# Causal attention with layer norms and a top-two mixture of experts

A Trainium2 kernel in raw Bass, and a series of changes to it. Each change is traced through the code, then its result is given.

The tensor engine works through eight batches in two halves of the heads, filling PSUM banks that the scalar and vector engines empty, and each batch ends with a normalized `x1` saved to `x1_dram` and router logits. The logits are then normalized over rows and columns for `ITERS` rounds, two experts are chosen per token, and gpsimd scatters the token rows into expert slots in `xs_dram`. The 72 slot tiles pass through turn, up, turn and down steps shared by the tensor, scalar and vector engines, and gpsimd scatters their results into `ys_dram`. A last loop adds the two expert rows of each token to `x1_all`, normalizes the sum and stores it. Every order between engines comes from an explicit semaphore count: `consts_ready` for the constants, `prep_taken` and `out_taken` for the banks, `yo_ready` and `yo_sent` for the scatters.

## The inputs

The reference program's inputs, by name, type and shape:

~~~text
L0_attn_x: float32 [8, 512, 256]
L0_attn_Wk: float32 [256, 256]
L0_attn_Wq: float32 [256, 256]
L0_attn_Wv: float32 [256, 256]
L0_attn_Wo: float32 [256, 256]
L0_attn_bo: float32 [256]
L0_attn_kln_g: float32 [16]
L0_attn_kln_b: float32 [16]
L0_attn_qln_g: float32 [16]
L0_attn_qln_b: float32 [16]
L0_ffn_router_w: float32 [8, 256]
L0_ffn_router_b: float32 [8]
L0_ffn_temperature: float32 [1]
L0_ffn_wg: float32 [8, 256, 512]
L0_ffn_wp: float32 [8, 256, 512]
L0_ffn_wo: float32 [8, 512, 256]
~~~

## The kernel

This version passes the check below. Parts that the changes do not touch are left out, as marked.

~~~python
from contextlib import ExitStack
import concourse.bass as bass
from concourse import mybir
P = 128
NB, T, EMB = 8, 512, 256
H, D = 16, 16
E, FF, K = 8, 512, 2
TT = T // P
NT = NB * TT
EC = EMB // P
FC = FF // P
HH = H // 2
PAIRS = HH // 2
SW = 64
EPS = 1e-5
QK_SCALE = EMB ** -0.25
MASKED = -1e30
SLOT_TILES = NB * T * K // P + E
SLOTS = SLOT_TILES * P
XW = EMB + 1
ITERS = 3
ALU = mybir.AluOpType
ACT = mybir.ActivationFunctionType
AX = mybir.AxisListType.X
F32 = mybir.dt.float32
F32R = mybir.dt.float32r
BF16 = mybir.dt.bfloat16
I32 = mybir.dt.int32
U32 = mybir.dt.uint32
MAXB = 6
STEPS_HALF = TT + 2 * PAIRS + MAXB * PAIRS
STEPS_BATCH = EC + 2 * STEPS_HALF
OUT_HALF = PAIRS + 1
OUT_BATCH = 2 * OUT_HALF + 2 + EC + 1
PIECES = 6 * PAIRS
def at_least(engine, semaphore, value):
    if not isinstance(value, int) or value > 0:
        engine.wait_ge(semaphore, value)
class Chain:
    def __init__(self, engine, semaphore, count):
        self.engine, self.semaphore, self.count = engine, semaphore, count
    def __call__(self, instruction):
        self.count += 1
        instruction.then_inc(self.semaphore, 1)
        self.engine.wait_ge(self.semaphore, self.count)
def layer(nc, x, Wk, Wq, Wv, Wo, bo, kln_g, kln_b, qln_g, qln_b, router_w, router_b,
          temperature, wg, wp, wo, out):
    x_tiles = x.rearrange("b (t p) e -> b p t e", p=P)
    out_tiles = out.rearrange("b (t p) e -> (b t) p e", p=P)
    x1_dram = nc.dram_tensor("x1_dram", [NB, P, TT, EMB], F32, kind="Internal").ap()
    xs_dram = nc.dram_tensor("xs_dram", [SLOTS, XW], F32, kind="Internal").ap()
    ys_dram = nc.dram_tensor("ys_dram", [NB * T * K + SLOTS, EMB], F32, kind="Internal").ap()
    with ExitStack() as ctx:
        def sb(name, shape, dt=F32, where=ctx):
            return where.enter_context(nc.sbuf_tensor(name, shape, dt))
        def bank(name, shape=(P, 512), dt=F32, where=ctx):
            return where.enter_context(nc.psum_tensor(name, list(shape), dt))
        def sem(name):
            return ctx.enter_context(nc.semaphore(name))
        experts = sb("experts", [P, 2, E * EC * FF])
        wg_sb = experts[:, 0, :].rearrange("p (e n) -> p e n", e=E)
        wp_sb = experts[:, 1, :].rearrange("p (e n) -> p e n", e=E)
        flat = experts[:, :, :].rearrange("p a n -> p (a n)")
        w_rows = flat[:, 2 * E * EC * FF - 8 * EMB:].rearrange("p (i c e) -> p i c e", i=4, c=2)
        empty_slots = flat[:, 0:SLOT_TILES // 2 * XW].rearrange("p (t w) -> p t w", w=XW)
        ident = sb("ident", [P, P])
        ident_b = sb("ident_b", [P, P], BF16)
        ones = sb("ones", [P, P])
        ones_b = sb("ones_b", [P, P], BF16)
        before_b = sb("before_b", [P, P], BF16)
        mask_ij = sb("mask_ij", [P, P], BF16)
        mask_ji = sb("mask_ji", [P, P], BF16)
        eps_col = sb("eps_col", [P, 1])
        eps4_col = sb("eps4_col", [P, 1])
        logits = sb("logits", [P, TT, NB, E])
        rb_row = sb("rb_row", [P, E])
        temp_col = sb("temp_col", [P, 1])
        inv_temp = sb("inv_temp", [P, 1])
        att_mem = ExitStack()
        a = lambda name, shape, dt=F32: sb(name, shape, dt, att_mem)
        w_qkvT = a("w_qkvT", [P, EC, 2, 3, P])
        w_oT = a("w_oT", [P, EC, EMB])
        w_mean = a("w_mean", [P, 2, EC, H])
# ... lines 84 to 211 left out
        y_ln_ready = sem("y_ln_ready")
        y_seed_ready = sem("y_seed_ready")
        y_newton = sem("y_newton")
        x1_ready = sem("x1_ready")
        x1_saved = sem("x1_saved")
        route_v = sem("route_v")
        route_a = sem("route_a")
        route_p = sem("route_p")
        rows_max = sem("rows_max")
        wait_passed = sem("wait_passed")
        send_passed = sem("send_passed")
        choice_ready = sem("choice_ready")
        iotas_ready = sem("iotas_ready")
        x1_loaded = sem("x1_loaded")
        scattered = [sem(f"scattered{k}") for k in range(K)]
        rows_named = sem("rows_named")
        slots_ready = sem("slots_ready")
        tiles_ready = sem("tiles_ready")
        xg_loaded = [sem(f"xg_loaded{i}") for i in range(2)]
        xg_turned = sem("xg_turned")
# ... lines 232 to 250 left out
        PARAMS = 11
# ... lines 252 to 271 left out
        def all_batches(engine, *stages):
            project, turn, maxima = stages[2:5]
            project(0, 0)
            turn(0, 0)
            for p in range(PAIRS):
                maxima(0, 0, p)
            batch(0, True, *stages)
            with engine.Fori(1, NB - 1) as b:
                batch(b, True, *stages)
            batch(NB - 1, False, *stages)
        def prep_step(b, half, step):
            i = step if half == 0 else EC + STEPS_HALF + step
            return STEPS_BATCH * b + i, i % 2, STEPS_BATCH // 2 * b + i // 2
        def at_project(b, half, t):
            return prep_step(b, half, (EC if half == 0 else 0) + t)
        def at_turn(b, half, qk, p):
            return prep_step(b, half, (EC if half == 0 else 0) + TT + (1 - qk) * PAIRS + p)
        def at_maxima(b, half, p, i):
            return prep_step(b, half, (EC if half == 0 else 0) + TT + 2 * PAIRS + MAXB * p + i)
        def routed(i, k):
            return 1 + 7 * i + k
        MAX_REGIONS = [[(0, 3, 0)], [(1, 3, 0)], [(0, 2, 0), (0, 0, 384)], [(1, 2, 0), (1, 0, 384)],
                       [(0, 1, 0)], [(1, 1, 0)]]
        ST_REGIONS = [[(0, 0, 0)], [(1, 0, 0)], [(0, 1, 0), (0, 3, 384)], [(1, 1, 0), (1, 3, 384)],
                      [(0, 2, 0)], [(1, 2, 0)]]
        WIDTH = [512, 512, 512, 512, 256, 256]
        PLACE = {(h, j): (i, c) for i, regions in enumerate(ST_REGIONS) for h, j, c in regions}
        def prep_done(engine, step):
            _, k, uses = step
            engine.wait_ge(prep_taken[k], uses + 1)
        block = ctx.enter_context(nc.Block())
        @block.sync
        def _(sp):
# ... lines 305 to 310 left out
            for to, row in rows:
                sp.dma_start(to, row.partition_broadcast(P)).then_inc(inputs_loaded, 16)
            sp.dma_start(temp_col[:, :], temperature.partition_broadcast(P)).then_inc(inputs_loaded, 16)
            sp.dma_start(x_res[:, :, :], x_tiles[0]).then_inc(res_loaded, 16)
# ... lines 315 to 318 left out
            def load_x(b):
                sp.wait_ge(prep_full, STEPS_BATCH * (b - 1) + EC)
                sp.dma_start(x_in[:, :, :], x_tiles[bass.ds(b, 1)].rearrange("o p t e -> (o p) t e")).then_inc(
                    x_loaded, 16)
            def batch_io(b, last):
                if not last:
                    sp.wait_ge(out_taken, OUT_BATCH * b + 2 * OUT_HALF + 2)
                    sp.dma_start(x_res[:, :, :], x_tiles[bass.ds(b + 1, 1)].rearrange(
                        "o p t e -> (o p) t e")).then_inc(res_loaded, 16)
                sp.wait_ge(x1_ready, TT * (b + 1))
                sp.dma_start(x1_dram[bass.ds(b, 1)].rearrange("o p t e -> (o p) t e"), x1[:, :, :]).then_inc(
                    x1_saved, 16)
# ... lines 331 to 346 left out
            def load_slots(i, par):
                t = 2 * i + par
                sp.dma_start(xg[par][:, :], xs_dram[bass.ds(t * P, P), :]).then_inc(xg_loaded[par], 16)
# ... lines 350 to 355 left out
            for par in range(2):
                sp.wait_ge(yo_sent[par], 16 * (SLOT_TILES // 2))
            y_rows = ys_dram[0:NB * T * K, :].rearrange("(t p k) e -> t p k e", p=P, k=K)
            def load_two(g, j):
                sp.dma_start(y_two[j][:, :, :], y_rows[bass.ds(4 * g + j, 1)].rearrange(
                    "o p k e -> (o p) k e")).then_inc(yt_loaded[j], 16)
            def store(g, j):
                sp.wait_ge(comb_ready, 4 * g + j + 1)
                sp.dma_start(out_tiles[bass.ds(4 * g + j, 1)].rearrange("o p e -> (o p) e"),
                             acc[j][:, :]).then_inc(stored[j], 16)
            for j in range(4):
                load_two(0, j)
            with sp.Fori(0, NT // 4 - 1) as g:
                for j in range(4):
                    sp.wait_ge(comb_b, 4 * g + j + 1)
# ... lines 371 to 376 left out
                sp.wait_ge(stored[j], 16 * (NT // 4))
        @block.gpsimd
        def _(pool):
            pool.memset(ident[:, :], 0.0).then_inc(consts_ready, 1)
            pool.memset(ones[:, :], 1.0).then_inc(consts_ready, 1)
            pool.memset(ones_b[:, :], 1.0).then_inc(consts_ready, 1)
            pool.memset(mask_ij[:, :], 0.0).then_inc(consts_ready, 1)
            pool.memset(mask_ji[:, :], 0.0).then_inc(consts_ready, 1)
            pool.memset(eps_col[:, :], EPS).then_inc(consts_ready, 1)
            pool.memset(eps4_col[:, :], EPS / 4).then_inc(consts_ready, 1)
            pool.wait_ge(consts_ready, 7)
            pool.affine_select(out=ident[:, :], in_=ident[:, :], compare_op=ALU.not_equal, fill=1.0, base=0,
                               pattern=[[-1, P]], channel_multiplier=1).then_inc(consts_ready, 1)
            pool.affine_select(out=mask_ij[:, :], in_=mask_ij[:, :], compare_op=ALU.is_ge, fill=MASKED, base=0,
                               pattern=[[-1, P]], channel_multiplier=1).then_inc(consts_ready, 1)
            pool.affine_select(out=mask_ji[:, :], in_=mask_ji[:, :], compare_op=ALU.is_ge, fill=MASKED, base=0,
                               pattern=[[1, P]], channel_multiplier=-1).then_inc(consts_ready, 1)
            pool.affine_select(out=before_b[:, :], in_=ones_b[:, :], compare_op=ALU.is_gt, fill=0.0, base=0,
                               pattern=[[1, P]], channel_multiplier=-1).then_inc(consts_ready, 1)
            pool.wait_ge(consts_ready, 8)
            pool.tensor_copy(ident_b[:, :], ident[:, :]).then_inc(consts_ready, 1)
            for i in range(2):
                pool.memset(stack[i][:, :, :, :, 32:48].bitcast(F32), 0.0).then_inc(consts_ready, 1)
                pool.memset(v_aug[i][:, :, :, D:D + 1], 1.0).then_inc(consts_ready, 1)
            pool.wait_ge(consts_ready, 16)
            for i in range(2):
                pool.memset(stack[i][:, :, 1, :, 32:34].bitcast(F32), 1.0).then_inc(consts_ready, 1)
            def project(b, half):
                u = 2 * b + half
                pool.wait_ge(raw_ready, TT * (u + 1))
                at_least(pool, low_ready, 2 * u)
                pool.tensor_tensor(squares[:, :, :], raw[:, :, :], raw[:, :, :], ALU.mult).then_inc(squares_ready, 1)
                pool.memset(stack[half][:, :, 0, :, 32:34].bitcast(F32), 0.0).then_inc(max_cleared, 1)
                pool.wait_ge(normed_ready, u + 1)
                n4 = normed[:, :, :].rearrange("p t (s n) -> p (t s) n", n=D)
                for s in range(2):
                    v = normed[:, :, s * P:(s + 1) * P].rearrange("p t (h d) -> p t h d", d=D)
                    g = gains[:, s:s + 1, :].unsqueeze(2).broadcast_to([P, TT, HH, D])
                    pool.tensor_tensor(v, v, g, ALU.mult).then_inc(gained, 1)
                pool.wait_ge(gained, 2 * (u + 1))
                for s in range(2):
                    v = normed[:, :, s * P:(s + 1) * P].rearrange("p t (h d) -> p t h d", d=D)
                    g = shifts[:, s:s + 1, :].unsqueeze(2).broadcast_to([P, TT, HH, D])
                    pool.tensor_tensor(v, v, g, ALU.add).then_inc(shifted, 1)
            def nothing(*_):
                pass
            def finish_half(b, half):
                if half == 0:
                    pool.wait_ge(res_loaded, 16 * (b + 1))
                    pool.tensor_tensor(x_res[:, :, :], x_res[:, :, :],
                                       bo_row[:, :].unsqueeze(1).broadcast_to([P, TT, EMB]), ALU.add).then_inc(
                        res_ready, 1)
            pool.wait_ge(w_ready, 3)
# ... lines 430 to 439 left out
            pool.iota(expert_iota[:, :], [[1, E]], base=0, channel_multiplier=0,
                      allow_small_or_imprecise_dtypes=True).then_inc(iotas_ready, 1)
            pool.iota(tile_iota[:, :], [[1, SLOT_TILES]], base=0, channel_multiplier=0,
                      allow_small_or_imprecise_dtypes=True).then_inc(iotas_ready, 1)
            pool.iota(result_row[:, :].bitcast(I32), [[K * P, NT]], base=0, channel_multiplier=K).then_inc(
# ... lines 445 to 447 left out
            for k in range(K):
                pool.wait_ge(rows_named, k + 1)
                if k == 0:
                    pool.wait_ge(slots_ready, 1)
                for t in range(NT):
                    pool.indirect_dma_start(xs_dram, bass.IndirectOffsetOnAxis(slot_u[:, k, t % TT * NB + t // TT:t % TT * NB + t // TT + 1], 0),
                                            x1_all[:, t, :], None).then_inc(scattered[k], 16)
            with pool.Fori(0, SLOT_TILES // 2) as i:
                for par in range(2):
                    pool.wait_ge(yo_ready, 2 * (2 * i + par + 1))
                    pool.sem_inc(send_passed, 1)
                    pool.indirect_dma_start(ys_dram, bass.IndirectOffsetOnAxis(y_at[par][:, 0:1], 0),
                                            y_out[par][:, :], None).then_inc(yo_sent[par], 16)
        @block.scalar
        def _(act):
            act.preload_act_table_set("natural_log_exp_and_others")
            def scores(b, half, p):
                u = 2 * b + half
                act.wait_ge(out_full, OUT_BATCH * b + OUT_HALF * half + p + 1)
                act.copy(qT[half][:, p, :], out_bank[:, :]).then_inc(out_taken, 1)
                for i in range(6):
                    idx = 6 * p + i
                    if i == 0:
                        at_least(act, pv_done, PAIRS * u + p - 1)
                    act.wait_ge(st_full, PIECES * u + idx + 1)
                    act.activation(probsT[p % 2][:, i, 0:WIDTH[i]], st_bank[idx % 4][:, 0:WIDTH[i]], ACT.Exp).then_inc(st_taken[idx % 4], 1)
            def project(b, half):
                u = 2 * b + half
                if half == 0:
                    for c in range(EC):
                        n, k, _ = prep_step(b, 0, c)
                        act.wait_ge(prep_full, n + 1)
                        act.copy(xT[:, c, :], prep_bank[k][:, :]).then_inc(prep_taken[k], 1)
                at_least(act, normed_ready, u)
                for t in range(TT):
                    n, k, _ = at_project(b, half, t)
                    act.wait_ge(prep_full, n + 1)
                    act.copy(raw[:, t, :], prep_bank[k][:, 0:2 * P]).then_inc(raw_ready, 1)
                    act.copy(v_aug[half][:, t, :, 0:D],
                             prep_bank[k][:, 2 * P:3 * P].rearrange("p (h d) -> p h d", d=D)).then_inc(
                        prep_taken[k], 1)
                act.wait_ge(ssum_ready, u + 1)
                act.activation(nt[0][:, :, :], ssum[:, :, :], ACT.Ln, bias=eps_col[:, :],
                               scale=1.0 / D).then_inc(ln_ready, 1)
                act.wait_ge(ln_ready, u + 1)
                act.activation(nt[1][:, :, :], nt[0][:, :, :], ACT.Exp, scale=-0.5).then_inc(seed_ready, 1)
            def turn(b, half):
                u = 2 * b + half
                act.wait_ge(high_ready, u + 1)
                act.copy(stack[half][:, :, 0, :, 48:64], stack[half][:, :, 0, :, 0:D].bitcast(F32)).then_inc(
                    again_ready, 1)
                act.copy(stack[half][:, :, 1, :, 16:32], stack[half][:, :, 1, :, 0:D].bitcast(F32)).then_inc(
                    again_ready, 1)
                for p in range(PAIRS):
                    n, k, _ = at_turn(b, half, 1, p)
                    act.wait_ge(prep_full, n + 1)
                    act.copy(kT[half][:, p, :], prep_bank[k][:, :]).then_inc(prep_taken[k], 1)
            def nothing(*_):
                pass
            def finish_half(b, half):
                act.wait_ge(out_full, OUT_BATCH * b + OUT_HALF * half + PAIRS + 1)
                act.copy(headsT[:, half, :], out_bank[:, :]).then_inc(out_taken, 1)
            def finish_batch(b):
                act.wait_ge(y_mv_ready, TT * (b + 1))
                act.activation(yn[0][:, :], y_mv[:, :, 1], ACT.Ln, bias=eps_col[:, :]).then_inc(y_ln_ready, 1)
                act.wait_ge(y_ln_ready, b + 1)
                act.activation(yn[1][:, :], yn[0][:, :], ACT.Exp, scale=-0.5).then_inc(y_seed_ready, 1)
                for c in range(EC):
                    act.wait_ge(out_full, OUT_BATCH * b + 2 * OUT_HALF + 2 + c + 1)
                    act.copy(x1T[:, c, :], out_bank[:, :]).then_inc(out_taken, 1)
            act.wait_ge(consts_ready, 18)
            all_batches(act, scores, nothing, project, turn, nothing, finish_half, finish_batch)
            for i in range(ITERS):
                act.wait_ge(route_v, routed(i, 1))
                act.activation(exps[:, :, :], logits[:, :, :, :].rearrange("p t b e -> p (t b) e"),
                               ACT.Exp).then_inc(route_a, 1)
                act.wait_ge(route_v, routed(i, 2))
                act.activation(row_b[:, :], row_a[:, :], ACT.Ln).then_inc(route_a, 1)
                act.wait_ge(route_v, routed(i, 4))
                act.activation(col_exps[:, :], st_bank[0][0:NB * E, :], ACT.Exp, bias=col_nmax[:, :],
                               accum_out=col_sum[:, :]).then_inc(route_a, 1)
                act.wait_ge(route_a, 4 * i + 3)
                act.activation(col_ln[:, :], col_sum[:, :], ACT.Ln).then_inc(route_a, 1)
            act.wait_ge(route_v, routed(ITERS, 0))
            act.activation(gates[:, :, :], logits[:, :, :, :].rearrange("p t b e -> p (t b) e"),
                           ACT.Exp).then_inc(route_a, 1)
            def tile(i, par):
                t = 2 * i + par
                act.wait_ge(xg_turned, t + 1)
                act.copy(xgT[par][:, :, :], x_bank[:, 0:EMB].rearrange("p (c n) -> p c n", c=EC)).then_inc(
                    xgT_ready, 1)
                act.wait_ge(gp_full, t + 1)
                act.activation(gate_act[par][:, :], g_bank[:, :], ACT.Relu).then_inc(relu_ready, 1)
                act.wait_ge(hid_turned, t + 1)
                act.copy(hidT[par][:, :, :], h_bank[:, :].rearrange("p (c n) -> p c n", c=FC)).then_inc(
                    hidT_ready, 1)
            with act.Fori(0, SLOT_TILES // 2) as i:
                tile(i, 0)
                tile(i, 1)
            with act.Fori(0, NT // 4) as g:
                act.wait_ge(comb_mv, 4 * (g + 1))
                act.activation(zn[0][:, :], z_mv[:, :, 1], ACT.Ln, bias=eps4_col[:, :]).then_inc(comb_ln, 1)
                act.wait_ge(comb_ln, g + 1)
                act.activation(zn[1][:, :], zn[0][:, :], ACT.Exp, scale=-0.5).then_inc(comb_seed, 1)
        @block.vector
        def _(dve):
            def rsqrt_newton(seed, half_v, t2, t3, to, var, scale, chain, count, ready, at, eps=EPS):
                dve.tensor_scalar(half_v, var, -0.5 * scale, -0.5 * eps, ALU.mult, ALU.add).then_inc(chain, 1)
                dve.wait_ge(ready, at)
                dve.wait_ge(chain, count + 1)
                dve.tensor_tensor(t2, half_v, seed, ALU.mult).then_inc(chain, 1)
                dve.wait_ge(chain, count + 2)
                dve.tensor_tensor(t3, t2, seed, ALU.mult).then_inc(chain, 1)
                dve.wait_ge(chain, count + 3)
                dve.scalar_tensor_tensor(out=to, in0=t3, scalar=1.5, in1=seed, op0=ALU.add,
                                         op1=ALU.mult).then_inc(chain, 1)
                dve.wait_ge(chain, count + 4)
            dve.wait_ge(inputs_loaded, 16 * 12)
            dve.tensor_scalar(gains[:, :, :], gains[:, :, :], QK_SCALE, None, ALU.mult).then_inc(w_ready, 1)
            dve.tensor_scalar(shifts[:, :, :], shifts[:, :, :], QK_SCALE, None, ALU.mult).then_inc(w_ready, 1)
            dve.tensor_scalar(inv_temp[:, :], temp_col[:, :], 0.1, None, ALU.max).then_inc(w_ready, 1)
            dve.wait_ge(w_ready, 3)
            dve.reciprocal(inv_temp[:, :], inv_temp[:, :]).then_inc(w_ready, 1)
# ... lines 571 to 583 left out
            for i in range(2):
                for c in range(EC):
                    dve.tensor_reduce(w_mean[:, i, c, :], w_qkvT[:, c, :, i, :].rearrange(
                        "p h (g d) -> p h g d", d=D), AX, ALU.add).then_inc(w_mean_done, 1)
            dve.wait_ge(w_mean_done, 4)
            for i in range(2):
                for c in range(EC):
                    for h in range(2):
                        v = w_qkvT[:, c, h, i, :].rearrange("p (g d) -> p g d", d=D)
                        m = w_mean[:, i, c, h * HH:(h + 1) * HH].unsqueeze(2).broadcast_to([P, HH, D])
                        dve.scalar_tensor_tensor(out=v, in0=m, scalar=-1.0 / D, in1=v, op0=ALU.mult,
                                                 op1=ALU.add).then_inc(w_ready, 1)
            def values(b, half, p):
                u = 2 * b + half
                if p % 2 == 0:
                    return
                g = p // 2
                o = pv_bank[:, 0:TT * 4 * (D + 1)].rearrange("p (t h d) -> p t h d", t=TT, h=4)
                dve.wait_ge(pv_done, PAIRS * u + p + 1)
                dve.reciprocal(recip[:, :, :], o[:, :, :, D]).then_inc(recip_ready, 1)
                dve.wait_ge(recip_ready, 2 * u + g + 1)
                dve.tensor_tensor(heads[:, :, g * 4 * D:(g + 1) * 4 * D].rearrange("p t (h d) -> p t h d", h=4),
                                  o[:, :, :, 0:D], recip[:, :, :].unsqueeze(3).broadcast_to([P, TT, 4, D]),
                                  ALU.mult).then_inc(heads_ready, 1)
            def project(b, half):
                u = 2 * b + half
                dve.wait_ge(squares_ready, u + 1)
                dve.tensor_reduce(ssum[:, :, :], squares[:, :, :].rearrange("p t (h d) -> p t h d", d=D), AX,
                                  ALU.add).then_inc(ssum_ready, 1)
                dve.wait_ge(ssum_ready, u + 1)
                rsqrt_newton(nt[1][:, :, :], nt[2][:, :, :], nt[3][:, :, :], nt[4][:, :, :], rstd[:, :, :],
                             ssum[:, :, :], 1.0 / D, newton, 4 * u, seed_ready, u + 1)
                dve.tensor_tensor(normed[:, :, :].rearrange("p t (h d) -> p t h d", d=D),
                                  raw[:, :, :].rearrange("p t (h d) -> p t h d", d=D),
                                  rstd[:, :, :].unsqueeze(3).broadcast_to([P, TT, 2 * HH, D]),
                                  ALU.mult).then_inc(normed_ready, 1)
            def turn(b, half):
                u = 2 * b + half
# ... lines 622 to 653 left out
            def nothing(*_):
                pass
            def finish_batch(b):
                dve.wait_ge(res_ready, b + 1)
                for i in range(2):
                    dve.wait_ge(out_full, OUT_BATCH * b + 2 * OUT_HALF + i + 1)
                    dve.tensor_tensor(y[:, 2 * i:2 * i + 2, :], out_bank[:, :].rearrange("p (t e) -> p t e", t=2),
                                      x_res[:, 2 * i:2 * i + 2, :], ALU.add).then_inc(
                        out_taken, 1)
                dve.wait_ge(out_taken, OUT_BATCH * b + 2 * OUT_HALF + 2)
                for t in range(TT):
                    dve.bn_stats(y_stats[:, t, :], y[:, t, :]).then_inc(y_stats_ready, 1)
                dve.wait_ge(y_stats_ready, TT * (b + 1))
                dve.sem_inc(wait_passed, 1)
                for t in range(TT):
                    dve.bn_aggr(y_mv[:, t, :], y_stats[:, t, :]).then_inc(y_mv_ready, 1)
                dve.wait_ge(y_mv_ready, TT * (b + 1))
                rsqrt_newton(yn[1][:, :], yn[2][:, :], yn[3][:, :], yn[4][:, :], y_rstd[:, :], y_mv[:, :, 1], 1.0,
                             y_newton, 4 * b, y_seed_ready, b + 1)
                at_least(dve, x1_saved, 16 * b)
                for t in range(TT):
                    dve.tensor_scalar(x1[:, t, :], y[:, t, :], y_mv[:, t, 0:1], y_rstd[:, t:t + 1], ALU.subtract,
                                      ALU.mult).then_inc(x1_ready, 1)
                dve.wait_ge(out_full, OUT_BATCH * (b + 1))
                dve.tensor_tensor(logits[:, :, bass.ds(b, 1), :].rearrange("p t o e -> p (t o) e"),
                                  out_bank[:, 0:TT * E].rearrange("p (t e) -> p t e", e=E),
                                  rb_row[:, :].unsqueeze(1).broadcast_to([P, TT, E]), ALU.add).then_inc(
                    out_taken, 1)
            all_batches(dve, nothing, values, project, turn, maxima, nothing, finish_batch)
            lg = logits[:, :, :, :].rearrange("p t b e -> p (t b) e")
            dve.wait_ge(out_taken, OUT_BATCH * NB)
            dve.tensor_scalar(lg, lg, inv_temp[:, 0:1], None, ALU.mult).then_inc(route_v, 1)
            for i in range(ITERS):
                dve.wait_ge(route_v, routed(i, 0))
# ... lines 688 to 691 left out
                dve.wait_ge(route_a, 4 * i + 1)
                dve.tensor_reduce(row_a[:, :], exps[:, :, :], AX, ALU.add).then_inc(route_v, 1)
                dve.wait_ge(route_a, 4 * i + 2)
                dve.tensor_tensor(lg, lg, row_b[:, :].unsqueeze(2).broadcast_to([P, NT, E]), ALU.subtract).then_inc(
# ... lines 696 to 702 left out
                dve.tensor_scalar(col_diag[:, :], ident[0:NB * E, 0:NB * E], col_lse[:, 0:1], None,
                                  ALU.mult).then_inc(route_v, 1)
                dve.wait_ge(route_p, 2 * i + 2)
                cols = st_bank[1][:, 0:NB * E].rearrange("p (b e) -> p b e", b=NB).unsqueeze(1).broadcast_to(
# ... lines 707 to 724 left out
            for k in range(K):
                link(dve.tensor_tensor(chosen[k][:, :, :], best_atf[:, :, k:k + 1].broadcast_to([P, NT, E]),
                                       expert_iota[:, :].unsqueeze(1).broadcast_to([P, NT, E]), ALU.is_equal))
            dve.tensor_tensor(chosen_b[:, :, :], chosen[0][:, :, :], chosen[1][:, :, :], ALU.add).then_inc(choice_ready, 1)
            dve.wait_ge(route_p, 2 * ITERS + 1)
            link(dve.tensor_copy(counts[:, :, :], st_bank[3][:, 0:NT * E].rearrange("p (t e) -> p t e", e=E)))
# ... lines 731 to 748 left out
            link(dve.tensor_tensor(past[:, :, :], src_e[0:1, :].unsqueeze(1).broadcast_to([1, SLOT_TILES, E]),
                                   tile_iota[:, :].unsqueeze(2).broadcast_to([1, SLOT_TILES, E]), ALU.is_le))
            link(dve.tensor_reduce(tile_ef[:, :], past[:, :, :], AX, ALU.add))
            dve.tensor_scalar(tile_e[:, :], tile_ef[:, :], float(E - 1), None, ALU.min).then_inc(tiles_ready, 1)
            link(dve.tensor_tensor(other[:, :, :], upto[:, :, :], counts[:, :, :], ALU.subtract))
            link(dve.tensor_tensor(other[:, :, :], other[:, :, :],
                                   st_bank[2][:, 0:NT * E].rearrange("p (t e) -> p t e", e=E), ALU.add))
            link(dve.tensor_tensor(slot_all[:, :, :], other[:, :, :],
                                   first_slot[:, :].unsqueeze(1).broadcast_to([P, NT, E]), ALU.add))
            for k in range(K):
                link(dve.tensor_tensor(slot_of[k][:, :, :], slot_all[:, :, :], chosen[k][:, :, :], ALU.mult))
                link(dve.tensor_reduce(slot_f[:, k, :], slot_of[k][:, :, :], AX, ALU.add))
            dve.tensor_copy(slot_u[:, :, :], slot_f[:, :, :]).then_inc(slots_ready, 1)
            dve.wait_ge(x1_loaded, 16 * NB)
            dve.tensor_copy(x1_all[:, :, EMB].bitcast(U32), result_row[:, :]).then_inc(rows_named, 1)
            link(dve.tensor_tensor(top_sum[:, :], best[:, :, 0], best[:, :, 1], ALU.add))
            link(dve.tensor_scalar(top_sum[:, :], top_sum[:, :], 1e-8, None, ALU.add))
            link(dve.reciprocal(top_sum[:, :], top_sum[:, :]))
            link(dve.tensor_scalar(top_sum[:, :], top_sum[:, :], 0.5, None, ALU.mult))
            link(dve.tensor_tensor(top_gate[:, :, :].rearrange("p (b t) k -> p t b k", b=NB),
                                   best[:, :, 0:K].rearrange("p (t b) k -> p t b k", b=NB),
                                   top_sum[:, :].rearrange("p (t b) -> p t b", b=NB).unsqueeze(3).broadcast_to(
                                       [P, TT, NB, K]), ALU.mult))
            dve.wait_ge(scattered[0], 16 * NT)
            dve.tensor_scalar(x1_all[:, :, EMB].bitcast(U32), result_row[:, :], 1.0, None, ALU.add).then_inc(
                rows_named, 1)
            def tile(i, par, first):
                t = 2 * i + par
                dve.wait_ge(relu_ready, t + 1)
                dve.tensor_tensor(hid[par][:, :], gate_act[par][:, :], p_bank[:, :], ALU.mult).then_inc(hid_ready, 1)
                dve.wait_ge(yo_full, t + 1)
                if not first:
                    dve.wait_ge(yo_sent[par], 16 * i)
                dve.tensor_copy(y_out[par][:, :], y_bank[:, 0:EMB]).then_inc(yo_ready, 1)
                dve.tensor_copy(y_at[par][:, :], xg[par][:, EMB:EMB + 1].bitcast(U32)).then_inc(yo_ready, 1)
# ... lines 784 to 788 left out
            def four(g, first):
                for j in range(4):
                    dve.wait_ge(yt_loaded[j], 16 * (g + 1))
                    if not first:
                        dve.wait_ge(stored[j], 16 * g)
                    dve.scalar_tensor_tensor(out=acc[j][:, :], in0=y_two[j][:, 0, :],
                                             scalar=top_gate[:, bass.ds(4 * g + j, 1), 0],
                                             in1=x1_all[:, bass.ds(4 * g + j, 1), 0:EMB].rearrange(
                                                 "p o e -> p (o e)"), op0=ALU.mult, op1=ALU.add).then_inc(comb_a, 1)
                for j in range(4):
                    dve.wait_ge(comb_a, 4 * g + j + 1)
                    dve.scalar_tensor_tensor(out=acc[j][:, :], in0=y_two[j][:, 1, :],
                                             scalar=top_gate[:, bass.ds(4 * g + j, 1), 1], in1=acc[j][:, :],
                                             op0=ALU.mult, op1=ALU.add).then_inc(comb_b, 1)
                for j in range(4):
                    dve.wait_ge(comb_b, 4 * g + j + 1)
                    dve.bn_stats(z_stats[:, j, :], acc[j][:, :]).then_inc(comb_stats, 1)
                dve.wait_ge(comb_stats, 4 * (g + 1))
                dve.sem_inc(wait_passed, 1)
                for j in range(4):
                    dve.bn_aggr(z_mv[:, j, :], z_stats[:, j, :]).then_inc(comb_mv, 1)
                dve.wait_ge(comb_mv, 4 * (g + 1))
                rsqrt_newton(zn[1][:, :], zn[2][:, :], zn[3][:, :], zn[4][:, :], z_rstd[:, :], z_mv[:, :, 1], 1.0,
                             comb_newton, 4 * g, comb_seed, g + 1, EPS / 4)
                for j in range(4):
                    dve.tensor_scalar(acc[j][:, :], acc[j][:, :], z_mv[:, j, 0:1], z_rstd[:, j:j + 1], ALU.subtract,
                                      ALU.mult).then_inc(comb_ready, 1)
            four(0, True)
            with dve.Fori(1, NT // 4) as g:
                four(g, False)
        @block.tensor
        def _(pe):
            pe.wait_ge(consts_ready, 18)
            pe.wait_ge(inputs_loaded, 16 * 12)
            for i in range(4):
                for c in range(EC):
                    for r in range(2):
                        last = pe.transpose(st_bank[i][:, c * EMB + r * P:c * EMB + (r + 1) * P],
                                            w_rows[:, i, r, c * P:(c + 1) * P], ident[:, :])
                last.then_inc(w_turned, 1)
            for c in range(EC):
                last = pe.transpose(out_bank[:, c * E:(c + 1) * E], rw_rows[:, c * P:(c + 1) * P], ident[0:E, 0:E])
            last.then_inc(w_turned, 1)
            pe.wait_ge(w_ready, 12)
            def prep_wait(n, k, uses):
                at_least(pe, prep_taken[k], uses)
                return prep_bank[k]
            def project(b, half):
                if half == 0:
                    pe.wait_ge(x_loaded, 16 * (b + 1))
                    for c in range(EC):
                        step = prep_step(b, 0, c)
                        to = prep_wait(*step)
                        for t in range(TT):
                            last = pe.transpose(to[:, t * P:(t + 1) * P], x_in[:, t, c * P:(c + 1) * P], ident[:, :])
                        last.then_inc(prep_full, 1)
                    for c in range(EC):
                        prep_done(pe, prep_step(b, 0, c))
                for t in range(TT):
                    to = prep_wait(*at_project(b, half, t))
                    for c in range(EC):
                        last = pe.matmul(to[:, 0:3 * P], xT[:, c, t * P:(t + 1) * P],
                                         w_qkvT[:, c, half, :, :].rearrange("p s n -> p (s n)"),
                                         start=c == 0, stop=c == EC - 1)
                    last.then_inc(prep_full, 1)
            def turn(b, half):
# ... lines 855 to 858 left out
                for s in (1, 0):
                    for p in range(PAIRS):
                        to = prep_wait(*at_turn(b, half, s, p))
                        for t in range(TT):
                            last = pe.transpose(to[:, t * P:(t + 1) * P],
# ... lines 864 to 866 left out
            def maxima(b, half, p):
# ... lines 868 to 870 left out
                for i, regions in enumerate(MAX_REGIONS):
                    to = prep_wait(*at_maxima(b, half, p, i))
                    for n, (h, t, c) in enumerate(regions):
                        rows = slice(h * SW, (h + 1) * SW)
# ... lines 875 to 917 left out
            def finish_half(b, half):
                u = 2 * b + half
                pe.wait_ge(heads_ready, 2 * (u + 1))
                at_least(pe, out_taken, OUT_BATCH * b + OUT_HALF * half + PAIRS)
                for t in range(TT):
                    last = pe.transpose(out_bank[:, t * P:(t + 1) * P], heads[:, t, :], ident[:, :])
                last.then_inc(out_full, 1)
            def finish_batch(b):
                at = OUT_BATCH * b + 2 * OUT_HALF
                pe.wait_ge(out_taken, at)
                for i in range(2):
                    pe.wait_ge(out_taken, at + i)
                    for t in range(2):
                        for c in range(EC):
# ... lines 932 to 936 left out
                for c in range(EC):
                    pe.wait_ge(out_taken, at + 2 + c)
                    for t in range(TT):
                        last = pe.transpose(out_bank[:, t * P:(t + 1) * P], x1[:, t, c * P:(c + 1) * P], ident[:, :])
                    last.then_inc(out_full, 1)
                pe.wait_ge(out_taken, at + 2 + EC)
                for t in range(TT):
                    for c in range(EC):
# ... lines 945 to 961 left out
            def turn_x(i, par):
                t = 2 * i + par
                pe.wait_ge(xg_loaded[par], 16 * (i + 1))
                at_least(pe, xgT_ready, t)
                for c in range(EC):
                    last = pe.transpose(x_bank[:, c * P:(c + 1) * P], xg[par][:, c * P:(c + 1) * P], ident[:, :])
                last.then_inc(xg_turned, 1)
            def up(i, par):
                t = 2 * i + par
                e = pe.value_load(tile_e[0:1, bass.ds(t, 1)], min_val=0, max_val=E - 1)
                pe.wait_ge(xgT_ready, t + 1)
                at_least(pe, hid_ready, t)
                for w, to in ((wg_sb, g_bank), (wp_sb, p_bank)):
                    for c in range(EC):
                        last = pe.matmul(to[:, :], xgT[par][:, c, :],
                                         w[:, bass.ds(e, 1), c * FF:(c + 1) * FF].rearrange("p o n -> p (o n)"),
                                         start=c == 0, stop=c == EC - 1)
                last.then_inc(gp_full, 1)
            def turn_h(i, par):
                t = 2 * i + par
                pe.wait_ge(hid_ready, t + 1)
                at_least(pe, hidT_ready, t)
                for c in range(FC):
                    last = pe.transpose(h_bank[:, c * P:(c + 1) * P], hid[par][:, c * P:(c + 1) * P], ident[:, :])
                last.then_inc(hid_turned, 1)
            def down(i, par):
                t = 2 * i + par
                e = pe.value_load(tile_e[0:1, bass.ds(t, 1)], min_val=0, max_val=E - 1)
                pe.wait_ge(hidT_ready, t + 1)
                at_least(pe, yo_ready, 2 * t)
                for c in range(FC):
                    last = pe.matmul(y_bank[:, 0:EMB], hidT[par][:, c, :],
                                     w_slice(wo_sb, e, c * EMB, EMB), start=c == 0, stop=c == FC - 1)
                last.then_inc(yo_full, 1)
            def w_slice(w, e, at, n):
                return w[:, bass.ds(e, 1), at:at + n].rearrange("p o n -> p (o n)")
            pe.wait_ge(tiles_ready, 1)
            pe.wait_ge(slots_ready, 1)
            pe.wait_ge(experts_loaded, 16 * 3 * E)
            turn_x(0, 0)
            up(0, 0)
            turn_x(0, 1)
            with pe.Fori(0, SLOT_TILES // 2 - 1) as i:
                turn_h(i, 0)
                up(i, 1)
                down(i, 0)
                turn_x(i + 1, 0)
                turn_h(i, 1)
                up(i + 1, 0)
                down(i, 1)
                turn_x(i + 1, 1)
            n = SLOT_TILES // 2 - 1
            turn_h(n, 0)
            up(n, 1)
# ... lines 1016 to 1018 left out
_INS = ["L0_attn_x", "L0_attn_Wk", "L0_attn_Wq", "L0_attn_Wv", "L0_attn_Wo", "L0_attn_bo", "L0_attn_kln_g",
        "L0_attn_kln_b", "L0_attn_qln_g", "L0_attn_qln_b", "L0_ffn_router_w", "L0_ffn_router_b",
        "L0_ffn_temperature", "L0_ffn_wg", "L0_ffn_wp", "L0_ffn_wo"]
def kernel(**inputs):
# ... lines 1023 to 1027 left out
    for name in _INS:
        v = np.ascontiguousarray(inputs[name])
        arrays[f"in_{name}"] = v
        args.append(nc.dram_tensor(f"in_{name}", v.shape, mybir.dt.from_np(v.dtype), kind="ExternalInput").ap())
    args.append(nc.dram_tensor("out_dram", (NB, T, EMB), F32, kind="ExternalOutput").ap())
# ... lines 1033 to 1036 left out
~~~

## The check

Each version is built for the chip and then run in the instruction-level simulator with its race detector on. The run must end, and the outputs must be finite and agree with the reference within bounds. A version can fail by a data race (a PSUM bank conflict among them), a semaphore race, a deadlock, NaN or inf, wrong values, a read of memory that it has not written, or a refusal by the build. The simulator fills memory that was never written with NaN and refuses most reads of bytes that still belong to an earlier tile.

## Change 1, to the kernel above

~~~diff
--- before.py
+++ after.py
@@ -71,7 +71,6 @@
         mask_ij = sb("mask_ij", [P, P], BF16)
         mask_ji = sb("mask_ji", [P, P], BF16)
         eps_col = sb("eps_col", [P, 1])
-        eps4_col = sb("eps4_col", [P, 1])
         logits = sb("logits", [P, TT, NB, E])
         rb_row = sb("rb_row", [P, E])
         temp_col = sb("temp_col", [P, 1])
@@ -218,8 +217,6 @@
         route_a = sem("route_a")
         route_p = sem("route_p")
         rows_max = sem("rows_max")
-        wait_passed = sem("wait_passed")
-        send_passed = sem("send_passed")
         choice_ready = sem("choice_ready")
         iotas_ready = sem("iotas_ready")
         x1_loaded = sem("x1_loaded")
@@ -383,8 +380,7 @@
             pool.memset(mask_ij[:, :], 0.0).then_inc(consts_ready, 1)
             pool.memset(mask_ji[:, :], 0.0).then_inc(consts_ready, 1)
             pool.memset(eps_col[:, :], EPS).then_inc(consts_ready, 1)
-            pool.memset(eps4_col[:, :], EPS / 4).then_inc(consts_ready, 1)
-            pool.wait_ge(consts_ready, 7)
+            pool.wait_ge(consts_ready, 6)
             pool.affine_select(out=ident[:, :], in_=ident[:, :], compare_op=ALU.not_equal, fill=1.0, base=0,
                                pattern=[[-1, P]], channel_multiplier=1).then_inc(consts_ready, 1)
             pool.affine_select(out=mask_ij[:, :], in_=mask_ij[:, :], compare_op=ALU.is_ge, fill=MASKED, base=0,
@@ -393,12 +389,12 @@
                                pattern=[[1, P]], channel_multiplier=-1).then_inc(consts_ready, 1)
             pool.affine_select(out=before_b[:, :], in_=ones_b[:, :], compare_op=ALU.is_gt, fill=0.0, base=0,
                                pattern=[[1, P]], channel_multiplier=-1).then_inc(consts_ready, 1)
-            pool.wait_ge(consts_ready, 8)
+            pool.wait_ge(consts_ready, 7)
             pool.tensor_copy(ident_b[:, :], ident[:, :]).then_inc(consts_ready, 1)
             for i in range(2):
                 pool.memset(stack[i][:, :, :, :, 32:48].bitcast(F32), 0.0).then_inc(consts_ready, 1)
                 pool.memset(v_aug[i][:, :, :, D:D + 1], 1.0).then_inc(consts_ready, 1)
-            pool.wait_ge(consts_ready, 16)
+            pool.wait_ge(consts_ready, 15)
             for i in range(2):
                 pool.memset(stack[i][:, :, 1, :, 32:34].bitcast(F32), 1.0).then_inc(consts_ready, 1)
             def project(b, half):
@@ -455,7 +451,6 @@
             with pool.Fori(0, SLOT_TILES // 2) as i:
                 for par in range(2):
                     pool.wait_ge(yo_ready, 2 * (2 * i + par + 1))
-                    pool.sem_inc(send_passed, 1)
                     pool.indirect_dma_start(ys_dram, bass.IndirectOffsetOnAxis(y_at[par][:, 0:1], 0),
                                             y_out[par][:, :], None).then_inc(yo_sent[par], 16)
         @block.scalar
@@ -515,7 +510,7 @@
                 for c in range(EC):
                     act.wait_ge(out_full, OUT_BATCH * b + 2 * OUT_HALF + 2 + c + 1)
                     act.copy(x1T[:, c, :], out_bank[:, :]).then_inc(out_taken, 1)
-            act.wait_ge(consts_ready, 18)
+            act.wait_ge(consts_ready, 17)
             all_batches(act, scores, nothing, project, turn, nothing, finish_half, finish_batch)
             for i in range(ITERS):
                 act.wait_ge(route_v, routed(i, 1))
@@ -546,7 +541,7 @@
                 tile(i, 1)
             with act.Fori(0, NT // 4) as g:
                 act.wait_ge(comb_mv, 4 * (g + 1))
-                act.activation(zn[0][:, :], z_mv[:, :, 1], ACT.Ln, bias=eps4_col[:, :]).then_inc(comb_ln, 1)
+                act.activation(zn[0][:, :], z_mv[:, :, 1], ACT.Ln, bias=eps_col[:, :]).then_inc(comb_ln, 1)
                 act.wait_ge(comb_ln, g + 1)
                 act.activation(zn[1][:, :], zn[0][:, :], ACT.Exp, scale=-0.5).then_inc(comb_seed, 1)
         @block.vector
@@ -664,7 +659,6 @@
                 for t in range(TT):
                     dve.bn_stats(y_stats[:, t, :], y[:, t, :]).then_inc(y_stats_ready, 1)
                 dve.wait_ge(y_stats_ready, TT * (b + 1))
-                dve.sem_inc(wait_passed, 1)
                 for t in range(TT):
                     dve.bn_aggr(y_mv[:, t, :], y_stats[:, t, :]).then_inc(y_mv_ready, 1)
                 dve.wait_ge(y_mv_ready, TT * (b + 1))
@@ -803,13 +797,12 @@
                 for j in range(4):
                     dve.wait_ge(comb_b, 4 * g + j + 1)
                     dve.bn_stats(z_stats[:, j, :], acc[j][:, :]).then_inc(comb_stats, 1)
-                dve.wait_ge(comb_stats, 4 * (g + 1))
-                dve.sem_inc(wait_passed, 1)
                 for j in range(4):
+                    dve.wait_ge(comb_stats, 4 * g + j + 1)
                     dve.bn_aggr(z_mv[:, j, :], z_stats[:, j, :]).then_inc(comb_mv, 1)
                 dve.wait_ge(comb_mv, 4 * (g + 1))
                 rsqrt_newton(zn[1][:, :], zn[2][:, :], zn[3][:, :], zn[4][:, :], z_rstd[:, :], z_mv[:, :, 1], 1.0,
-                             comb_newton, 4 * g, comb_seed, g + 1, EPS / 4)
+                             comb_newton, 4 * g, comb_seed, g + 1)
                 for j in range(4):
                     dve.tensor_scalar(acc[j][:, :], acc[j][:, :], z_mv[:, j, 0:1], z_rstd[:, j:j + 1], ALU.subtract,
                                       ALU.mult).then_inc(comb_ready, 1)
@@ -818,7 +811,7 @@
                 four(g, False)
         @block.tensor
         def _(pe):
-            pe.wait_ge(consts_ready, 18)
+            pe.wait_ge(consts_ready, 17)
             pe.wait_ge(inputs_loaded, 16 * 12)
             for i in range(4):
                 for c in range(EC):
~~~

The change removes `eps4_col`, `wait_passed` and `send_passed`, lowers the `consts_ready` thresholds by one, uses `EPS` in the final normalization, and gives each final `bn_aggr` its own `comb_stats` wait. Two things are to be checked: whether each lowered `consts_ready` wait covers the writes its engine relies on, and whether the final normalization with `EPS` matches the reference within bounds while `top_sum` is still halved.

Without `eps4_col`, gpsimd counts six memsets, four `affine_select`s (7 to 10), the `ident_b` copy (11), the `stack` and `v_aug` memsets (12 to 15) and the last two `stack` memsets (16, 17). Its cores take instructions in order, so count n means the first n are complete. The wait for 6 covers the inputs of the `affine_select`s, 7 covers `ident` before its copy, 15 covers the bytes that 16 and 17 overwrite, and 17 on the scalar and tensor engines covers everything.

In `four`, the Newton step now uses `EPS`, and its seed reads `eps_col`, which holds `EPS` too. `top_sum` is still multiplied by 0.5, so `acc` stays `x1_all` plus half-weighted expert rows. Those `x1` rows are already normalized, so the variance is of order one. Raising the offset by 0.75e-5 moves the result by about 4e-6 of itself, far inside the bounds.

Each `bn_aggr` waits for `4 * g + j + 1`. The vector queue is strict FIFO, so that count includes the `bn_stats` that wrote `z_stats[:, j, :]`.

Verdict: it passes the check.

Result: the version passed the check.

## Change 2, to the kernel above

~~~diff
--- before.py
+++ after.py
@@ -398,7 +398,7 @@
             for i in range(2):
                 pool.memset(stack[i][:, :, :, :, 32:48].bitcast(F32), 0.0).then_inc(consts_ready, 1)
                 pool.memset(v_aug[i][:, :, :, D:D + 1], 1.0).then_inc(consts_ready, 1)
-            pool.wait_ge(consts_ready, 16)
+            pool.wait_ge(consts_ready, 15)
             for i in range(2):
                 pool.memset(stack[i][:, :, 1, :, 32:34].bitcast(F32), 1.0).then_inc(consts_ready, 1)
             def project(b, half):
@@ -455,7 +455,6 @@
             with pool.Fori(0, SLOT_TILES // 2) as i:
                 for par in range(2):
                     pool.wait_ge(yo_ready, 2 * (2 * i + par + 1))
-                    pool.sem_inc(send_passed, 1)
                     pool.indirect_dma_start(ys_dram, bass.IndirectOffsetOnAxis(y_at[par][:, 0:1], 0),
                                             y_out[par][:, :], None).then_inc(yo_sent[par], 16)
         @block.scalar
~~~

The change lowers the gpsimd `consts_ready` wait before the last `stack` memsets from 16 to 15 and removes the `send_passed` increment before the scatter into `ys_dram`. Two things are to be checked: whether count 15 covers every earlier memset whose bytes the last `stack` memsets overwrite, and whether the `yo_ready` wait alone orders the writes of `y_out[par]` and `y_at[par]` before the scatter.

In program order gpsimd raises `consts_ready` with seven memsets, four `affine_select`s (8 to 11), the `ident_b` copy (12), `stack[0]` (13), `v_aug[0]` (14), `stack[1]` (15) and `v_aug[1]` (16). The last two memsets write `stack[i][:, :, 1, :, 32:34]`, inside the columns `32:48` that 13 and 15 cleared. Each gpsimd core runs its instructions in order, so count 15 means both have landed. Only the `v_aug[1]` memset may still run, and it writes another buffer. The scalar and tensor engines keep their waits for 18, which include it.

For tile t = 2 * i + par the vector engine raises `yo_ready` twice, by the copy into `y_out[par]` and by the copy into `y_at[par]`. The Trainium skill's PSUM page calls its queue strict FIFO and says engine-attached updates fire on completion, so count 2 * (t + 1) means both copies are done. That wait now stands directly before the scatter. In the other direction, `dve.wait_ge(yo_sent[par], 16 * i)` holds the next write of `y_out[par]` until the i earlier scatters of that buffer have completed.

Verdict: it passes the check.

Result: the version passed the check.

## Change 3, on top of change 1

~~~diff
--- before.py
+++ after.py
@@ -546,8 +546,8 @@
                 act.activation(zn[1][:, :], zn[0][:, :], ACT.Exp, scale=-0.5).then_inc(comb_seed, 1)
         @block.vector
         def _(dve):
-            def rsqrt_newton(seed, half_v, t2, t3, to, var, scale, chain, count, ready, at, eps=EPS):
-                dve.tensor_scalar(half_v, var, -0.5 * scale, -0.5 * eps, ALU.mult, ALU.add).then_inc(chain, 1)
+            def rsqrt_newton(seed, half_v, t2, t3, to, var, scale, chain, count, ready, at):
+                dve.tensor_scalar(half_v, var, -0.5 * scale, -0.5 * EPS, ALU.mult, ALU.add).then_inc(chain, 1)
                 dve.wait_ge(ready, at)
                 dve.wait_ge(chain, count + 1)
                 dve.tensor_tensor(t2, half_v, seed, ALU.mult).then_inc(chain, 1)
@@ -758,7 +758,6 @@
             link(dve.tensor_tensor(top_sum[:, :], best[:, :, 0], best[:, :, 1], ALU.add))
             link(dve.tensor_scalar(top_sum[:, :], top_sum[:, :], 1e-8, None, ALU.add))
             link(dve.reciprocal(top_sum[:, :], top_sum[:, :]))
-            link(dve.tensor_scalar(top_sum[:, :], top_sum[:, :], 0.5, None, ALU.mult))
             link(dve.tensor_tensor(top_gate[:, :, :].rearrange("p (b t) k -> p t b k", b=NB),
                                    best[:, :, 0:K].rearrange("p (t b) k -> p t b k", b=NB),
                                    top_sum[:, :].rearrange("p (t b) -> p t b", b=NB).unsqueeze(3).broadcast_to(
~~~

The change removes the `eps` parameter of `rsqrt_newton`, which now always uses `EPS`, and removes the multiplication of `top_sum` by 0.5 before `top_gate` is formed. Two things are to be checked: whether every `rsqrt_newton` caller's seed comes from a variance offset by the same `EPS`, and whether `top_gate` weights the expert rows against `x1_all` in the proportion the reference requires.

`rsqrt_newton` has three callers. In `project` the seed is made by `ACT.Ln` with `bias=eps_col[:, :]` and `scale=1.0 / D`, and the vector engine passes `1.0 / D` as well. In `finish_batch` and in `four` of the version it starts from, the seeds also read `eps_col`, and neither call passes an `eps`. `EPS` is the offset on both sides of all three, so dropping the parameter alters nothing.

`top_sum` is the sum of the two best gates plus 1e-8, inverted, and in the version it starts from halved, so the two entries of `top_gate` added up to about 0.5. `four` forms `acc` as `x1_all` plus the two weighted rows of `y_two`. The kernel at the top pairs that 0.5 with `EPS / 4`, which is what normalizing twice `x1` plus the experts with `EPS` becomes once its argument is halved.

Now the weights add up to 1 while `x1_all` keeps weight 1. The expert part is doubled against `x1`. The final normalization removes a common mean and scale, not a changed mixture, so the stored rows are wrong values.

Verdict: it gives wrong values.

Result: the version gave wrong values.

~~~text
output 0 (8, 512, 256): relative error 2.375e-01 (under 2e-2 is asked for); farthest at (5, 304, 178): -0.8427386283874512 for 0.4777469336986542
~~~

## Change 4, on top of change 1

~~~diff
--- before.py
+++ after.py
@@ -17,7 +17,7 @@
 MASKED = -1e30
 SLOT_TILES = NB * T * K // P + E
 SLOTS = SLOT_TILES * P
-XW = EMB + 1
+XW = EMB + 4
 ITERS = 3
 ALU = mybir.AluOpType
 ACT = mybir.ActivationFunctionType
~~~

The change widens `XW` from `EMB + 1` to `EMB + 4`, and with it `xs_dram`, `empty_slots` and every other buffer sized by `XW`. Two things are to be checked: whether every column of `x1_all` that the scatter into `xs_dram` reads has been written, and whether the wider buffers fit in memory with `empty_slots` clear of `w_rows`.

`XW` becomes 260, so each row of `xs_dram` has columns 0 to 259, and the scatter's source `x1_all[:, t, :]` supplies that whole row. What fills `x1_all` keeps its width. `x1_dram` is declared with `EMB` = 256 columns, so a load from it gives columns 0 to 255, and the vector engine's two writes name `x1_all[:, :, EMB]`, column 256. With 257 columns these filled the row. The diff widens the row and brings no writer for columns 257 to 259.

`empty_slots` takes 36 * 260 = 9360 columns of `flat`, and `w_rows` starts at 16384 - 2048 = 14336, so those two stay apart. The fault lies in the row itself.

After `rows_named` and `slots_ready` reach 1, the first scatter reads three columns per partition that were not written as `x1_all`, and the check refuses the read. On a chip the outputs would not suffer: `turn_x` reads columns 0 to 255 of `xg[par]`, and `y_at[par]` takes column 256 alone.

Verdict: it reads memory that it has not written, or goes out of bounds.

Result: the version read memory that it had not written, or went out of bounds.

~~~text
RuntimeError: Attempt to read data for sbuf tensor x1_all (id: 63) accessed memory that's potentially conflicting with
  - w_qkvT (line 55, 
~~~

## Change 5, to the kernel above

~~~diff
--- before.py
+++ after.py
@@ -455,7 +455,6 @@
             with pool.Fori(0, SLOT_TILES // 2) as i:
                 for par in range(2):
                     pool.wait_ge(yo_ready, 2 * (2 * i + par + 1))
-                    pool.sem_inc(send_passed, 1)
                     pool.indirect_dma_start(ys_dram, bass.IndirectOffsetOnAxis(y_at[par][:, 0:1], 0),
                                             y_out[par][:, :], None).then_inc(yo_sent[par], 16)
         @block.scalar
@@ -515,7 +514,7 @@
                 for c in range(EC):
                     act.wait_ge(out_full, OUT_BATCH * b + 2 * OUT_HALF + 2 + c + 1)
                     act.copy(x1T[:, c, :], out_bank[:, :]).then_inc(out_taken, 1)
-            act.wait_ge(consts_ready, 18)
+            act.wait_ge(consts_ready, 17)
             all_batches(act, scores, nothing, project, turn, nothing, finish_half, finish_batch)
             for i in range(ITERS):
                 act.wait_ge(route_v, routed(i, 1))
~~~

The change removes the `send_passed` increment before the scatter into `ys_dram` and lowers the scalar engine's initial `consts_ready` wait from 18 to 17. Two things are to be checked: whether the scalar engine touches nothing that the last `stack[1]` memset writes without another wait ordering the two, and whether the `yo_ready` wait alone orders the writes of `y_out[par]` and `y_at[par]` before the scatter.

On gpsimd the 17th increment of `consts_ready` comes from the memset of `stack[0][:, :, 1, :, 32:34]` and the 18th from the same columns of `stack[1]`. Gpsimd cores run instructions in order, so at count 17 only the 18th can be open for the scalar engine. That engine meets `stack[half]` in `turn`: it reads columns 0 to 15 and writes 48 to 63 of plane 0, then reads columns 0 to 15 and writes 16 to 31 of plane 1. The open memset writes columns 32 and 33 of plane 1, so no element is shared. `eps_col` (6), `eps4_col` (7) and the `v_aug` memsets (14, 16) lie within 17. The tensor engine keeps its own wait for 18.

The vector engine's `tile` adds one to `yo_ready` with the copy into `y_out[par]` and one with the copy into `y_at[par]`. Its queue is strict FIFO, so after tile t = 2 * i + par the count is 2 * (t + 1) with both copies complete. gpsimd waits for exactly that number before `indirect_dma_start`, and the removed `sem_inc` between them carried no data.

Verdict: it passes the check.

Result: the version passed the check.
